# A change to a kernel

A Trainium2 kernel in raw Bass. Each change is traced through the code before it is run; then its result is given, and at the end why.

## The inputs

The reference program's inputs, by name, type and shape:

~~~text
x: float32 [32, 128, 256]
ctx_1024: float32 [32, 128, 256]
mask_BxS2_ik0: int32 [32, 128]
g_xattn: float32 [2]
g_ffn: float32 [2]
L0_xattn_W_Q: float32 [256, 256]
L0_xattn_b_Q: float32 [256]
L0_xattn_W_K: float32 [256, 256]
L0_xattn_b_K: float32 [256]
L0_xattn_W_V: float32 [256, 256]
L0_xattn_b_V: float32 [256]
L0_xattn_W_O: float32 [256, 256]
L0_xattn_b_O: float32 [256]
L0_ffn_router_w: float32 [256, 8]
L0_ffn_router_b: float32 [8]
L0_ffn_W1: float32 [8, 256, 1024]
L0_ffn_b1: float32 [8, 1024]
L0_ffn_W2: float32 [8, 1024, 256]
L0_ffn_b2: float32 [8, 256]
L1_xattn_Wq: float32 [256, 256]
L1_xattn_Wk: float32 [256, 256]
L1_xattn_Wv: float32 [256, 256]
L1_ffn_router_w: float32 [8, 256]
L1_ffn_w_gate: float32 [8, 512, 256]
L1_ffn_w_up: float32 [8, 512, 256]
L1_ffn_w_down: float32 [8, 256, 512]
~~~

## The kernel

This version passes the check below. Parts that the changes do not touch are left out, as marked.

~~~python
from contextlib import ExitStack
import numpy as np
import concourse.bass as bass
from concourse import mybir
F32 = mybir.dt.float32
F32R = mybir.dt.float32r
I32 = mybir.dt.int32
U32 = mybir.dt.uint32
ACT = mybir.ActivationFunctionType
ALU = mybir.AluOpType
AX = mybir.AxisListType
B, S, D, NH, DK = 32, 128, 256, 16, 16
T = B * S
E = 8
F0, F1 = 1024, 512
G = 4
NG = B // G
# ... lines 18 to 24 stand in the diff
JIT = 0.02
MAGIC = 0x5F3759DF
# ... lines 27 to 67 left out
    def up(self):
        self.n += 1
        return self.sem, 1
# ... lines 71 to 76 left out
    def wait_ge(self, sem, n):
        if n > self.been.get(sem.name, 0):
            self.eng.wait_ge(sem, n)
            self.been[sem.name] = n
class Part:
    def __init__(self, g, lo, hi):
        self.g, self.lo, self.hi, self.n, self.key = g, lo, hi, hi - lo, (g, lo)
        self.js, self.bs = slice(lo, hi), slice(g * G + lo, g * G + hi)
# ... lines 85 to 88 left out
PARTS = [Part(g, 0, G) for g in range(NG - 1)] + [Part(NG - 1, 0, G - 1), Part(NG - 1, G - 1, G)]
NU = 4 * B
FIRST, LAST = -21, 146
def grp(s, k):
    g, m = divmod(s - k + 16, 16)
    return g if m == 0 and 0 <= g < NG else None
# ... lines 95 to 97 left out
def program(nc, A):
    ctx = ExitStack()
    with ctx:
        def sb(name, shape, dt=F32):
            return ctx.enter_context(nc.sbuf_tensor(name, shape, dt))
        def mark(name, keys, step=1):
            return Mark(ctx.enter_context(nc.semaphore(name)), keys, step)
# ... lines 105 to 107 left out
        ys_d = [nc.dram_tensor(n, (2 * T, D), F32, kind="Internal").ap() for n in ("ys_scr", "ys1_scr")]
        cst = sb("cst", [128, NC_])
        X = sb("X", [128, B, D])
        KXR = sb("KXR", [128, 2 * 4096], F32R)
        PTR = sb("PTR", [128, 4096], F32R)
        VA = sb("VA", [128, 3, 2, NH, 17])
        WR = sb("WR", [128, 4, 2, 2, D], F32R)
        QR = sb("QR", [128, 2, 2, 2, 512], F32R)
        U1 = sb("U1", [128, W0N])
        U2 = sb("U2", [128, W0N])
# ... lines 118 to 124 stand in the diff
        rb = sb("rb", [128, E])
        bqk = sb("bqk", [128, 3, 2])
# ... lines 127 to 134 stand in the diff
        rsi = sb("rsi", [128, 2, 2, G], I32)
        mx = sb("mx", [128, 4, 4])
# ... lines 137 to 144 left out
        PX = sb("PX", [128, G, E])
        PM = sb("PM", [128, 2, G, E])
# ... lines 147 to 152 stand in the diff
        tlm = sb("tlm", [128, E, E])
        tge = sb("tge", [128, NT - E, E])
        tv = sb("tv", [128, 4, NT - E])
        tvi = sb("tvi", [128, 2, NT - E], I32)
        pdi = sb("pdi", [128, E], I32)
        KX = KXR[:, :].rearrange("p (r z m h k) -> p r z m h k", r=2, z=2, m=2, h=8)
        KXF = KXR[:, :].bitcast(F32).rearrange("p (r n) -> p r n", r=2)
# ... lines 160 to 167 stand in the diff
        b2s = XRf[:, 6 * D:8 * D].rearrange("p (r d) -> p r d", r=2)
        WS = XRf[:, 0:8 * D].rearrange("p (w t n) -> p w t n", w=4, t=2)
# ... lines 170 to 176 stand in the diff
        MI = U3[:, 3072:3584].bitcast(I32).rearrange("p (g k) -> p g k", g=G)
        MF = U3[:, 3584:4096].rearrange("p (g k) -> p g k", g=G)
        HB = U3[:, 0:4096].rearrange("p (r f n) -> p r f n", r=2, f=8)
        YF = [u[:, i * 2048:(i + 1) * 2048].rearrange("p (k g d) -> p k g d", k=2, g=G) for u in (U1, U2, U3) for i in range(2)]
        YL = U4[:, 0:8 * D].rearrange("p (r k d) -> p r k d", r=4, k=2)
# ... lines 182 to 188 stand in the diff
        oview = A["out"].rearrange("b s d -> s b d")
        xin = A["x"].rearrange("b s d -> s b d")
        def xr(g):
            return XR if g < NG - 1 else XR2
        LL = range(2)
        units = [(L, i) for L in LL for i in range(NU)]
# ... lines 195 to 199 left out
        tiles = [(L, i) for L in LL for i in range(NT)]
        NFs = (8, 4)
        hid = [(L, i, q) for L in LL for i in range(NT) for q in range(4)]
        hsp = [(L, i, q) for L in LL for i in range(NT) for q in ((0, 1, 2, 3), (1, 3))[L]]
        tile2 = [(L, i, a) for L in LL for i in range(NT) for a in range(2)]
        d_w = mark("d_w", range(8), 16)
        d_x = [mark(f"d_x{g}", [g], 16) for g in range(NG)]
        d_ctx = [mark(f"d_ctx{r}", [k for k in grps if k[1] % 2 == r], 16) for r in range(2)]
        d_mi = mark("d_mi", range(NG), 16)
# ... lines 209 to 215 stand in the diff
        d_pad = [mark(f"d_pad{x}", LL, 16) for x in range(E)]
        d_w2 = mark("d_w2", range(3), 16)
        d_yf = [mark(f"d_yf{r}", [(g, k) for g in range(NG) if g % 6 == r for k in range(2)], 16) for r in range(6)]
        d_out = mark("d_out", range(NG), 16)
        s_th, s_bq, s_ir, s_va = (mark(n, [0]) for n in ("s_th", "s_bq", "s_ir", "s_va"))
        s_kz = mark("s_kz", [(L, r) for L in LL for r in range(2)])
# ... lines 222 to 226 left out
        m_xt, m_q, m_k, m_v = (mark(n, gt2) for n in ("m_xt", "m_q", "m_k", "m_v"))
        m_ot, m_op = mark("m_ot", range(B)), mark("m_op", range(B))
        m_lt, m_lg, m_rk = mark("m_lt", prt2), mark("m_lg", prts), mark("m_rk", prts)
# ... lines 230 to 232 left out
        p_rs1 = mark("p_rs1", [k for k in grps if k[1]])
        p_rs2 = mark("p_rs2", [k for k in prts if k[1] < NG - 1])
# ... lines 235 to 258 stand in the diff
                fw = (F0, F1)[L] // 2
# ... lines 260 to 265 stand in the diff
                if s == 1 and L == 0:
                    out.append((("bo",), s_bov, (0,)))
                if L == 0 and (b := bat(s, 7)) is not None:
                    out.append((("ot", b), v_ot, (b,)))
                if L == 0 and (b := bat(s, 9)) is not None:
# ... lines 271 to 281 left out
        for L in LL:
# ... lines 283 to 286 left out
        def banks_out(w, L):
            w.wait_ge(*a_p[L, NU - 1])
            w.wait_ge(*a_pt[L, NU - 1])
            w.wait_ge(*v_on[L, B - 1])
            w.wait_ge(*a_v[L, NG - 1, 1])
# ... lines 292 to 299 stand in the diff
            (wh, wl), (xh, xl) = left, right
            e.matmul(o, wh, xh, start=first, stop=False)
            e.matmul(o, wh, xl, start=False, stop=False)
            return e.matmul(o, wl, xh, start=False, stop=done)
        def pe_proj(e, L, wi, src, m):
            ms = slice(m * 128, m * 128 + 128)
# ... lines 306 to 308 left out
        def pe_attention(e, w, L):
            if L == 1:
                experts_out(w, 0)
            for s in range(FIRST, LAST):
# ... lines 313 to 357 left out
                for h in range(2):
                    if (g := grp(s, 12 + 2 * h)) is not None:
                        w.wait_ge(*s_wl[L, 2])
                        w.wait_ge(*(a_v[L, g, 0] if h else v_q[L, g, 1]))
                        for j in range(2):
                            bs = slice((2 * h + j) * 128, (2 * h + j + 1) * 128)
# ... lines 364 to 421 left out
        def pe_turn_x(e, w, L, i):
            bank = XB[i % 2]
            w.wait_ge(*d_fx[i % 2][L, i])
            if i >= 2:
                w.wait_ge(*v_x[L, i - 2])
            for t in range(2):
# ... lines 428 to 462 stand in the diff
                e.activation(th[:, :], gt[:, :], ACT.Tanh).then_inc(*s_th(0))
            else:
                experts_out(w, 0)
                w.wait_ge(*d_w2[2])
            for i in range((4, 3)[L]):
                if i == 0:
                    w.wait_ge(*s_wq[L])
                e.activation(WR[:, i, 0], WS[:, i], ACT.Copy).then_inc(*s_wh(L, i))
            for s in range(FIRST, LAST):
# ... lines 472 to 534 left out
                for p in PARTS:
# ... lines 536 to 541 left out
                    for t in range(2):
                        if s == p.lt[t]:
# ... lines 544 to 547 left out
                            e.activation(LT[:, t, cs], BO_[:, cs], ACT.Copy).then_inc(*a_lt(*k, t))
# ... lines 549 to 556 left out
        def pad(e, w, L, x):
            w.wait_ge(*v_pd[L])
            v = e.value_load(pdi[0:1, x:x + 1], min_val=0, max_val=E * REG - TS)
# ... lines 560 to 617 stand in the diff
            e.tensor_scalar(v, mv[:, r, js, 1], EPS, None, ALU.add).then_inc(*v_c.up())
            w.wait_ge(*v_c.now)
            e.tensor_scalar(rsi[:, r, 0, js], v.bitcast(I32), 1, None, ALU.arith_shift_right).then_inc(*v_c.up())
            w.wait_ge(*v_c.now)
            return e.tensor_scalar(rsi[:, r, 1, js], rsi[:, r, 0, js], -1.0, float(MAGIC), ALU.mult, ALU.add)
        def rsqrt_steps(e, w, c, r, js, n):
            v, y, a, b = (rs[:, r, i, js] for i in range(4))
            for k in n:
                cur = y if k else rsi[:, r, 1, js].bitcast(F32)
                w.wait_ge(*c.now)
                e.tensor_tensor(a, cur, cur, ALU.mult).then_inc(*c.up())
# ... lines 629 to 637 left out
        def dve_rests(e, w, L, s):
            bank4 = BK[:, :].rearrange("p (b k) -> p b k", b=G)
            for m in range(2):
                if (g := grp(s, 2 * m)) is not None:
                    w.wait_ge(*a_k[L, g, m])
                    hi = KT[:, g % 2, :, 0, m].bitcast(F32)
# ... lines 644 to 652 left out
            for m in range(2):
                if (g := grp(s, 8 + 2 * m)) is not None:
                    w.wait_ge(*a_q[L, g, m])
                    hi, lo = (QR[:, g % 2, z, m].rearrange("p (b k) -> p b k", b=G) for z in range(2))
# ... lines 657 to 722 left out
        def dve_gates2(e, w, L, p):
            k, js = (L,) + p.key, p.js
            w.wait_ge(*a_gx[k])
            if L == 0:
                e.tensor_scalar(rt[:, 2, js, 0], rt[:, 1, js, 0], 1.0, None, ALU.add).then_inc(*v_c.up())
                w.wait_ge(*v_c.now)
                e.reciprocal(GA[:, 0, 0, p.bs], rt[:, 2, js, 0]).then_inc(*v_c.up())
                w.wait_ge(*v_c.now)
                e.tensor_tensor(GA[:, 0, 1, p.bs], GA[:, 0, 0, p.bs], rt[:, 1, js, 0], ALU.mult).then_inc(*v_c.up())
                return
            for z in range(2):
                f, x_ = rt[:, 2 + 3 * z, js], rt[:, 3 + 3 * z, js]
                e.tensor_tensor(x_, x_, f, ALU.mult).then_inc(*v_c.up())
                w.wait_ge(*v_c.now)
                e.tensor_reduce(rt[:, 7, js, z], x_, AX.X, ALU.add).then_inc(*v_c.up())
                w.wait_ge(*v_c.now)
                e.reciprocal(GA[:, 1, z, p.bs], rt[:, 7, js, z]).then_inc(*v_c.up())
        def dve_rank2(e, w, L, p):
# ... lines 741 to 749 stand in the diff
                w.wait_ge(*v_c.now)
                e.tensor_tensor(CR[:, b + 1], CR[:, b], BO_[:, 32 + j * E:32 + (j + 1) * E], ALU.add).then_inc(*v_c.up())
            w.wait_ge(*v_c.now)
            e.tensor_tensor(PX[:, js], BO_[:, 0:n * E].rearrange("p (g e) -> p g e", g=n), CR[:, p.bs], ALU.add).then_inc(*v_c.up())
            w.wait_ge(*v_c.now)
            e.tensor_tensor(PX[:, js], PX[:, js], cst[:, C_REG:C_REG + n * E].rearrange("p (g e) -> p g e", g=n), ALU.add).then_inc(*v_c.up())
            w.wait_ge(*v_c.now)
            for z in range(2):
                e.tensor_tensor(PM[:, z, js], MM[:, z, js], PX[:, js], ALU.mult).then_inc(*v_c.up())
            w.wait_ge(*v_c.now)
            e.tensor_reduce(PF[:, :, js], PM[:, :, js, :], AX.X, ALU.add).then_inc(*v_c.up())
# ... lines 761 to 764 left out
        def dve_attention(e, w, L):
# ... lines 766 to 779 left out
            for s in range(FIRST, LAST):
                if (b := bat(s, 6)) is not None:
# ... lines 782 to 789 left out
                    e.tensor_tensor(ON[:, b % 2].rearrange("p (h d) -> p h d", h=NH), o[:, :, 0:16],
                                    rec[:, b % 2, :, None].to_broadcast([128, NH, 16]), ALU.mult).then_inc(*v_on(L, b))
                    if L == 1:
                        w.wait_ge(*v_on[1, b])
                        e.scalar_tensor_tensor(X[:, b], ON[:, b % 2], th[:, 1:2], X[:, b], ALU.mult, ALU.add).then_inc(*v_xup(1, b))
                dve_rests(e, w, L, s - 1)
                if 0 <= s + 3 < NU:
# ... lines 797 to 800 left out
                    e.tensor_reduce(mx[:, i % 4], SB_[i % 3][:, :].rearrange("p (h k) -> p h k", h=4), AX.X, ALU.min).then_inc(*v_mx(L, i))
                if L == 1:
# ... lines 803 to 815 stand in the diff
                        w.wait_ge(*(v_yl[b] if L else d_x[g][g]))
                        e.bn_stats(st6[:, 0, j], X[:, b]).then_inc(*v_c.up())
# ... lines 818 to 821 left out
                if (g := grp(s, 2)) is not None:
                    dve_rsqrt_start(e, w, 0, slice(0, G)).then_inc(*v_st1(L, g))
                    if g == 0:
                        w.wait_ge(*v_st1[L, 0])
                        rsqrt_steps(e, w, v_c, 0, slice(0, G), (0, 1, 2)).then_inc(*v_c.up())
# ... lines 827 to 884 left out
        def dve_lists(e, w, L):
# ... lines 886 to 907 left out
            e.tensor_reduce(tv[:, 1], tge[:, :, :], AX.X, ALU.add).then_inc(*v_c.up())
            w.wait_ge(*v_c.now)
            e.tensor_tensor(tge[:, :, :], tge[:, :, :], tl[:, 0:1, :].to_broadcast([128, NT - E, E]), ALU.mult).then_inc(*v_c.up())
            w.wait_ge(*v_c.now)
            e.tensor_reduce(tv[:, 2], tge[:, :, :], AX.X, ALU.add).then_inc(*v_c.up())
            w.wait_ge(*v_c.now)
            e.tensor_tensor(tv[:, 3], tv[:, 0], tv[:, 2], ALU.subtract).then_inc(*v_c.up())
            w.wait_ge(*v_c.now)
            e.tensor_scalar(tv[:, 2], tv[:, 1], float(REG), float(TS), ALU.mult, ALU.add).then_inc(*v_c.up())
            w.wait_ge(*v_c.now)
            e.scalar_tensor_tensor(tv[:, 3], tv[:, 3], float(TS), tv[:, 2], ALU.mult, ALU.add).then_inc(*v_c.up())
            w.wait_ge(*v_c.now)
# ... lines 920 to 972 stand in the diff
            for r in range(2):
                e.memset(KXF[:, r], 0.0).then_inc(*s_kz(L, r))
            if L == 0:
                e.memset(VA[:, :, :, :, 16:17], 1.0).then_inc(*s_va(0))
            for s in range(FIRST, LAST):
# ... lines 978 to 989 stand in the diff
                        rsqrt_steps(e, w, p_c, 0, slice(0, G), (0, 1, 2)).then_inc(*p_rs1(L, g))
                if L == 1 and (g := grp(s, 5)) is not None:
# ... lines 992 to 994 left out
                    e.tensor_scalar(MF, MI, -NEG_R, NEG_R, ALU.mult, ALU.add).then_inc(*p_mf(g))
                if L == 0 and (b := bat(s, 6)) is not None:
                    w.wait_ge(*s_bov[0])
                    w.wait_ge(*v_ln1[0, b // G])
                    e.tensor_tensor(X[:, b], X[:, b], bo[:, :], ALU.add).then_inc(*p_xb(b))
                for p in PARTS:
# ... lines 1001 to 1004 left out
                    if s == p.e0 + 4:
                        w.wait_ge(*v_xr[k])
                        for z in range(2):
                            tok = cst[:, C_TOK + z * B + p.bs.start:C_TOK + z * B + p.bs.stop]
                            ins = e.tensor_scalar(xr(g)[:, z, p.js, D:D + 1].rearrange("p g o -> p (g o)"), tok, 1.0, None, ALU.mult)
                        ins.then_inc(*p_tok(*k))
# ... lines 1011 to 1050 stand in the diff
                w.wait_ge(*v_tl[L])
            else:
                w.wait_ge(*d_pad[i][L])
            if i >= 2:
                w.wait_ge(*m_x[L, i - 2])
                w.wait_ge(*v_xi[L, i - 2])
            if i == E:
                for x in range(E):
# ... lines 1059 to 1074 stand in the diff
            if L == 0:
                sp_load_x(e, 0)
                for n, (dst, src) in enumerate((
                        (WS[:, :, :, :], A["w_qkvo"]), (cst[:, :], A["consts"]), (bqk[:, :, :], A["b_qkv"]),
                        (gt[:, 0:2], A["g_xattn"].partition_broadcast(128)), (gt[:, 2:4], A["g_ffn"].partition_broadcast(128)),
                        (bo[:, :], A["L0_xattn_b_O"].partition_broadcast(128)), (rw[:, :, :, :], A["rw"]),
                        (rb[:, :], A["L0_ffn_router_b"].partition_broadcast(128)))):
                    e.dma_start(dst, src).then_inc(*d_w(n))
            else:
                w.wait_ge(*v_y[0, NT - 1, 1])
                for n, name in enumerate(("Wq", "Wk", "Wv")):
                    e.dma_start(WS[:, n], A["L1_xattn_" + name].rearrange("(t p) n -> p t n", p=128)).then_inc(*d_w2(n))
                experts_out(w, 0)
            for s in range(FIRST, LAST):
# ... lines 1089 to 1099 left out
                if L == 1:
                    for j in range(G):
                        if (g := grp(s, -5 + j)) is not None:
# ... lines 1103 to 1105 left out
                            e.dma_start(YL[:, b % 2], ys_d[0].rearrange("(k b p) d -> p b k d", k=2, p=128)[:, b]).then_inc(*d_yl[b % 2](b))
                if (b := bat(s, -8)) is not None:
# ... lines 1108 to 1112 left out
                    for h in range(8):
                        hs = slice(16 * h, 16 * h + 16)
                        e.dma_start(KX[hs, v, :, :, h, :].rearrange("p z m k -> p (z m) k").bitcast(F32),
                                    KT[hs, g % 2, j].rearrange("p z m k -> p (z m) k").bitcast(F32)).then_inc(*d_k[v](L, b, h))
# ... lines 1117 to 1123 stand in the diff
                lo = 0 if g < NG - 1 else G - 1
                w.wait_ge(*d_sc[g % 2][L, g, lo, 1, G - 1])
            w.wait_ge(*v_xup[L, B - 1])
            if L == 0:
# ... lines 1128 to 1143 stand in the diff
            w = Once(e)
            for L in LL:
# ... lines 1146 to 1149 left out
            for g in range(NG):
                if g >= 6:
                    w.wait_ge(*v_yf[g - 6])
                for k in range(2):
                    e.dma_start(YF[g % 6][:, k], ysv[:, k, g * G:(g + 1) * G]).then_inc(*d_yf[g % 6](g, k))
        @block.gpsimd
        def _(e):
            w = Once(e)
# ... lines 1158 to 1168 stand in the diff
            for L in LL:
                act_attention(e, w, L)
                act_experts(e, w, L)
            for g in range(NG):
                w.wait_ge(*v_yf[g])
                e.dma_start(oview[:, g * G:(g + 1) * G, :], X[:, g * G:(g + 1) * G, :]).then_inc(*d_out(g))
            w.wait_ge(*d_out[NG - 1])
        @block.vector
        def _(e):
            w = Once(e)
            for L in LL:
# ... lines 1180 to 1194 stand in the diff
            for L in LL:
                pe_attention(e, w, L)
# ... lines 1197 to 1232 left out
~~~

## The check

Each version is built for the chip and then run in the instruction-level simulator with its race detector on. The run must end, and the outputs must be finite and agree with the reference within bounds. A version can fail by a data race, a semaphore race, a deadlock, NaN or inf, wrong values, a read of memory that it has not written, or a refusal by the build. The simulator fills memory that was never written with NaN and refuses most reads of bytes that still belong to an earlier tile.

## Change 1, to the kernel above

~~~diff
--- before.py
+++ after.py
@@ -18,7 +18,7 @@
 TS = 256
 REG = T + TS
 NT = (2 * T - E) // TS + E
-ROW = D + 2
+ROW = D + 1
 W0N = 2 * F0 + 8 * D + 8
 W1N = 2 * 2 * F1 + 4 * D
 EPS = 1e-5
@@ -118,7 +118,7 @@
         U3 = sb("U3", [128, 4096])
         XR = sb("XR", [128, 2, G, ROW])
         OT = sb("OT", [128, 2, 2, 2, 128], F32R)
-        U4 = sb("U4", [128, 4 * ROW + 4 * D])
+        U4 = sb("U4", [128, 4 * ROW + 4 * D + 4])
         MK = sb("MK", [128, 2, G, 128], F32R)
         IR = sb("IR", [128, 128], F32R)
         rw = sb("rw", [128, 2, 2, E])
@@ -127,8 +127,8 @@
         bo = sb("bo", [128, D])
         gt = sb("gt", [128, 4])
         th = sb("th", [128, 4])
-        xi = sb("xi", [128, 2, 2], I32)
-        xg = sb("xg", [128, 2, 2])
+        xi = sb("xi", [128, 4, 2], I32)
+        b1s = sb("b1s", [128, 2, 8])
         st6 = sb("st6", [128, 2, G, 6])
         mv = sb("mv", [128, 2, G, 2])
         rs = sb("rs", [128, 2, 4, G])
@@ -147,6 +147,7 @@
         PF = sb("PF", [128, 2, G])
         PI = sb("PI", [128, 2, 2, G], I32)
         GA = sb("GA", [128, 2, 2, B])
+        GT = sb("GT", [128, 2, 2, B])
         CR = sb("CR", [128, B + 1, E])
         tl = sb("tl", [128, 4, E])
         tli = sb("tli", [128, 2, E], I32)
@@ -160,8 +161,7 @@
         XS = QR[:, 0, :, 0, :]
         WH = KXR[:, 0:4096]
         WL = KXR[:, 4096:8192]
-        HH = PTR[:, 0:2048].rearrange("p (f n) -> p f n", f=8)
-        HL = PTR[:, 2048:4096].rearrange("p (f n) -> p f n", f=8)
+        HS = [v.rearrange("p (z f n) -> p z f n", z=2, f=8) for v in (PTR[:, 0:4096], WR[:, :, :, :, :].rearrange("p w z t n -> p (w z t n)"))]
         XT = PTR[:, 0:2048].rearrange("p (z t n) -> p z t n", z=2, t=2)
         CT = PTR[:, 2048:4096].rearrange("p (z t n) -> p z t n", z=2, t=2)
         XRf = XR[:, :, :, :].rearrange("p k g d -> p (k g d)")
@@ -170,7 +170,7 @@
         KT = U1[:, 0:4096].bitcast(F32R).rearrange("p (r b z m k) -> p r b z m k", r=2, b=G, z=2, m=2)
         LT = U2[:, 0:1024].rearrange("p (t n) -> p t n", t=2)
         XN = U2[:, 1024:2048].rearrange("p (g d) -> p g d", g=G)
-        XR2 = U2[:, 2040:4104].rearrange("p (k g d) -> p k g d", k=2, g=G)
+        XR2 = U2[:, 2048:2048 + 2 * G * ROW].rearrange("p (k g d) -> p k g d", k=2, g=G)
         CX = U2[:, 2048:4096].rearrange("p (r t n) -> p r t n", r=2, t=2)
         PB = U3[:, 0:1536].rearrange("p (r h k) -> p r h k", r=3, h=4)
         PT = U3[:, 1536:3072].rearrange("p (r h k) -> p r h k", r=3, h=4)
@@ -182,7 +182,6 @@
         ON = U4[:, 4 * D:6 * D].rearrange("p (r d) -> p r d", r=2)
         xt = U4[:, 0:4 * ROW].rearrange("p (r a d) -> p r a d", r=2, a=2)
         yo = U4[:, 4 * ROW:4 * ROW + 4 * D].rearrange("p (r a d) -> p r a d", r=2, a=2)
-        WB = [U1, U2]
         PS = [ctx.enter_context(nc.psum_tensor(f"ps{i}", [128, 512], F32)) for i in range(8)]
         SB_, PTB, OB, BK, BO_, HBK, YB, XB = PS[0:3], PS[3:5], PS[5], PS[6], PS[7], PS[0:4], PS[4:6], PS[6:8]
         ident = cst[:, C_ID:C_ID + 128]
@@ -209,7 +208,8 @@
         d_k = [mark(f"d_k{r}", [(L, b, h) for L, b in bats if b % 2 == r for h in range(8)], 16) for r in range(2)]
         d_yl = [mark(f"d_yl{r}", [b for b in range(B) if b % 2 == r], 16) for r in range(2)]
         d_sc = [mark(f"d_sc{r}", [(L,) + p.key + (z, j) for L in LL for p in PARTS if p.g % 2 == r for z in range(2) for j in range(p.lo, p.hi)], 16) for r in range(2)]
-        d_fw = [mark(f"d_fw{r}", [k for k in tiles if k[1] % 2 == r], 16) for r in range(2)]
+        d_fw = [mark(f"d_fw{n}", tiles, 16) for n in range(4)]
+        d_b1 = [mark(f"d_b1{r}", [i for i in range(NT) if i % 2 == r], 16) for r in range(2)]
         d_fx = [mark(f"d_fx{r}", [k for k in tiles if k[1] % 2 == r], 16) for r in range(2)]
         d_b2 = [mark(f"d_b2{r}", [i for i in range(NT) if i % 2 == r], 16) for r in range(2)]
         d_fy = [mark(f"d_fy{r}", [k for k in tile2 if k[1] % 2 == r], 16) for r in range(2)]
@@ -235,24 +235,22 @@
         p_mf, v_mk = mark("p_mf", range(NG)), mark("v_mk", range(NG))
         v_on, v_xup = mark("v_on", bats), mark("v_xup", bats)
         p_xb, a_ot, v_ot = (mark(n, range(B)) for n in ("p_xb", "a_ot", "v_ot"))
-        p_yl, v_yl = mark("p_yl", range(G, B)), mark("v_yl", range(B))
+        v_yl = mark("v_yl", range(B))
         v_rs2, v_xr, a_xr, p_tok, v_lg, v_sel, v_ga1, a_gx, v_ga, v_pi = (
             mark(n, prts) for n in ("v_rs2", "v_xr", "a_xr", "p_tok", "v_lg", "v_sel", "v_ga1", "a_gx", "v_ga", "v_pi"))
         a_lt = mark("a_lt", prt2)
         v_pd, v_tl = mark("v_pd", LL), mark("v_tl", LL)
         m_x, a_x, v_x, v_xi = (mark(n, tiles) for n in ("m_x", "a_x", "v_x", "v_xi"))
-        m_h, a_h, v_h = mark("m_h", hid), mark("a_h", hid), mark("v_h", hsp)
+        m_h, a_h, a_hh, v_h = mark("m_h", hid), mark("a_h", hid), mark("a_hh", hsp), mark("v_h", hsp)
         v_hm = mark("v_hm", [k[1:] for k in hid if k[0] == 1])
         m_dn, v_y = mark("m_dn", tile2), mark("v_y", [k for k in tile2 if k[0] == 0])
-        a_y = mark("a_y", tile2)
-        wparts = [(L, i, n) for L in LL for i in range(NT) for n in range(4)]
-        a_w = mark("a_w", wparts)
-        v_w = mark("v_w", [k for k in wparts if k[2] in (1, 2)])
-        p_w = mark("p_w", [k for k in wparts if k[2] in (0, 3)])
-        p_yf, v_yf = mark("p_yf", range(NG)), mark("v_yf", range(NG))
+        a_y = mark("a_y", [k for k in tile2 if k[0] == 1])
+        m_y = (v_y, a_y)
+        a_w = [mark(f"a_w{n}", tiles) for n in range(4)]
+        v_w1, v_w2, p_w0, p_w3 = (mark(n, tiles) for n in ("v_w1", "v_w2", "p_w0", "p_w3"))
+        l_w = (p_w0, v_w1, v_w2, p_w3)
+        v_yf = mark("v_yf", range(NG))
         v_c, p_c = chain("v_c"), chain("p_c")
-        def w_low(L, i, n):
-            return (v_w if n in (1, 2) else p_w)[L, i, n]
         def w_cols(L, wb, n):
             nf, o2 = NFs[L], (2 * F0, 4 * F1)[L]
             if n < 2:
@@ -260,6 +258,10 @@
                 return wb[:, 0:o2].rearrange("p (q f) -> p q f", q=o2 // (2 * fw))[:, :, n * fw:(n + 1) * fw]
             half = nf * D // 2
             return wb[:, o2 + (n - 2) * half:o2 + (n - 1) * half]
+        def w_raw(L, n):
+            if n < 2:
+                return U1[:, n * 1024:(n + 1) * 1024].rearrange("p (q f) -> p q f", q=(2, 4)[L])
+            return U1[:, n * 1024:n * 1024 + NFs[L] * D // 2]
         def bank7(L):
             out = []
             for s in range(FIRST, LAST):
@@ -292,8 +294,9 @@
             w.wait_ge(*v_pi[(L,) + PARTS[-1].key])
         def experts_out(w, L):
             w.wait_ge(*m_dn[L, NT - 1, 1])
-            w.wait_ge(*a_y[L, NT - 1, 1])
+            w.wait_ge(*m_y[L][L, NT - 1, 1])
             w.wait_ge(*v_h[L, NT - 1, 3])
+            w.wait_ge(*p_w3[L, NT - 1])
             w.wait_ge(*d_fy[(NT - 1) % 2][L, NT - 1, 1])
             w.wait_ge(*d_fy[NT % 2][L, NT - 2, 1])
         def three(e, o, left, right, first, done):
@@ -428,35 +431,41 @@
                 for a in range(2):
                     ins = e.transpose(bank[:, t * 256 + a * 128:t * 256 + (a + 1) * 128], xt[:, i % 2, a, t * 128:(t + 1) * 128], ident)
             ins.then_inc(*m_x(L, i))
+        def pe_up(e, w, L, i):
+            w.wait_ge(*v_x[L, i])
+            for q in range(4):
+                w.wait_ge(*l_w[q // 2][L, i])
+                if i:
+                    w.wait_ge(*(v_hm[i - 1, q] if L else a_h[0, i - 1, q]))
+                for z in range(2):
+                    f = q if L else 2 * q + z
+                    for t in range(2):
+                        c = t * (F0, F1)[L] + f * 128 + z * L * 2 * F1
+                        ins = three(e, HBK[q][:, z * 256:z * 256 + 256], (WH[:, c:c + 128], WL[:, c:c + 128]),
+                                    (XS[:, 0, t * 256:t * 256 + 256], XS[:, 1, t * 256:t * 256 + 256]), t == 0, t == 1)
+                ins.then_inc(*m_h(L, i, q))
+        def pe_down(e, w, L, i):
+            nf, o2 = NFs[L], (2 * F0, 4 * F1)[L]
+            if i:
+                w.wait_ge(*m_y[L][L, i - 1, 1])
+            for f in range(nf):
+                w.wait_ge(*v_h[L, i, f | 1 if L else f // 2])
+                w.wait_ge(*l_w[2 + 2 * f // nf][L, i])
+                for a in range(2):
+                    hs, c = slice(a * 128, a * 128 + 128), o2 + f * D
+                    ins = three(e, YB[a][:, 0:D], (HS[i % 2][:, 0, f, hs], HS[i % 2][:, 1, f, hs]), (WH[:, c:c + D], WL[:, c:c + D]), f == 0, f == nf - 1)
+                if f % (nf // 2) == nf // 2 - 1:
+                    ins.then_inc(*m_dn(L, i, 2 * f // nf))
         def pe_experts(e, w, L):
             banks_out(w, L)
-            nf, o2 = NFs[L], (2 * F0, 4 * F1)[L]
             pe_turn_x(e, w, L, 0)
             for i in range(NT):
-                w.wait_ge(*v_x[L, i])
-                for q in range(4):
-                    w.wait_ge(*w_low(L, i, q // 2))
-                    if i:
-                        w.wait_ge(*(v_hm[i - 1, q] if L else a_h[0, i - 1, q]))
-                    for z in range(2):
-                        f = q if L else 2 * q + z
-                        for t in range(2):
-                            c = t * (F0, F1)[L] + f * 128 + z * L * 2 * F1
-                            ins = three(e, HBK[q][:, z * 256:z * 256 + 256], (WH[:, c:c + 128], WL[:, c:c + 128]),
-                                        (XS[:, 0, t * 256:t * 256 + 256], XS[:, 1, t * 256:t * 256 + 256]), t == 0, t == 1)
-                    ins.then_inc(*m_h(L, i, q))
+                pe_up(e, w, L, i)
                 if i + 1 < NT:
                     pe_turn_x(e, w, L, i + 1)
                 if i:
-                    w.wait_ge(*(v_y if L == 0 else a_y)[L, i - 1, 1])
-                for f in range(nf):
-                    w.wait_ge(*v_h[L, i, f | 1 if L else f // 2])
-                    w.wait_ge(*w_low(L, i, 2 + 2 * f // nf))
-                    for a in range(2):
-                        hs, c = slice(a * 128, a * 128 + 128), o2 + f * D
-                        ins = three(e, YB[a][:, 0:D], (HH[:, f, hs], HL[:, f, hs]), (WH[:, c:c + D], WL[:, c:c + D]), f == 0, f == nf - 1)
-                    if f % (nf // 2) == nf // 2 - 1:
-                        ins.then_inc(*m_dn(L, i, 2 * f // nf))
+                    pe_down(e, w, L, i - 1)
+            pe_down(e, w, L, NT - 1)
         def act_attention(e, w, L):
             if L == 0:
                 w.wait_ge(*d_w[7])
@@ -560,58 +569,68 @@
             e.dma_start(xs_d[L][bass.ds(v, TS), :].rearrange("(a p) d -> p a d", a=2),
                         cst[:, C_PAD:C_PAD + ROW][:, None, :].to_broadcast([128, 2, ROW])).then_inc(*d_pad[x](L))
         def act_w(e, w, L, i, n):
-            w.wait_ge(*d_fw[i % 2][L, i])
-            e.activation(w_cols(L, WH, n), w_cols(L, WB[i % 2], n), ACT.Copy).then_inc(*a_w(L, i, n))
+            w.wait_ge(*d_fw[n][L, i])
+            if i:
+                w.wait_ge(*(m_h[L, i - 1, 2 * n + 1] if n < 2 else m_dn[L, i - 1, n - 2]))
+            e.activation(w_cols(L, WH, n), w_raw(L, n), ACT.Copy).then_inc(*a_w[n](L, i))
         def act_turn_x(e, w, L, i):
             w.wait_ge(*m_x[L, i])
             if i:
                 w.wait_ge(*m_h[L, i - 1, 3])
             e.activation(XS[:, 0], XB[i % 2][:, :], ACT.Copy).then_inc(*a_x(L, i))
+        def act_y(e, w, i):
+            w.wait_ge(*m_dn[1, i, 1])
+            if i >= 2:
+                w.wait_ge(*d_fy[i % 2][1, i - 2, 1])
+            for a in range(2):
+                e.activation(yo[:, i % 2, a], YB[a][:, 0:D], ACT.Copy).then_inc(*a_y(1, i, a))
+        def act_hidden(e, w, L, i, q):
+            r = i % 2
+            w.wait_ge(*m_h[L, i, q])
+            if i >= 2:
+                w.wait_ge(*v_h[L, i - 2, q | 1 if L else q])
+            if L == 0:
+                w.wait_ge(*d_b1[r][i])
+                for z in range(2):
+                    f = 2 * q + z
+                    ins = e.activation(HB[:, r, f], HBK[q][:, z * 256:z * 256 + 256], ACT.Relu, bias=b1s[:, r, f:f + 1])
+                ins.then_inc(*a_h(0, i, q))
+            else:
+                e.activation(HB[:, r, q], HBK[q][:, 0:256], ACT.Silu).then_inc(*a_h(1, i, q))
+        def act_hidden_high(e, w, L, i, q):
+            r, f = i % 2, (2 * q, q - 1)[L]
+            w.wait_ge(*(v_hm[i, q] if L else a_h[0, i, q]))
+            if i >= 2:
+                w.wait_ge(*m_dn[L, i - 2, 1])
+            e.activation(HS[r][:, 0, f:f + 2], HB[:, r, f:f + 2], ACT.Copy).then_inc(*a_hh(L, i, q))
         def act_experts(e, w, L):
-            nf = NFs[L]
             for x in range(1, 4):
                 pad(e, w, L, x)
             w.wait_ge(*m_s[L, NU - 1])
-            for n in range(4):
-                act_w(e, w, L, 0, n)
+            act_w(e, w, L, 0, 0)
+            act_w(e, w, L, 0, 1)
             w.wait_ge(*m_t[L, NU - 1])
             w.wait_ge(*m_av[L, NU - 1])
             act_turn_x(e, w, L, 0)
             for i in range(NT):
-                r = i % 2
+                if L == 1 and i >= 2:
+                    act_y(e, w, i - 2)
                 if i:
-                    for n in (2, 3):
-                        w.wait_ge(*m_dn[L, i - 1, n - 2])
-                        act_w(e, w, L, i, n)
+                    act_w(e, w, L, i - 1, 3)
                 for q in range(4):
-                    w.wait_ge(*m_h[L, i, q])
-                    if i >= 2:
-                        w.wait_ge(*v_h[L, i - 2, 3])
-                    if L == 0:
-                        b1 = WB[r][:, 2 * F0 + 8 * D:2 * F0 + 8 * D + 8]
-                        for z in range(2):
-                            f = 2 * q + z
-                            ins = e.activation(HB[:, r, f], HBK[q][:, z * 256:z * 256 + 256], ACT.Relu, bias=b1[:, f:f + 1])
-                    else:
-                        ins = e.activation(HB[:, r, q], HBK[q][:, 0:256], ACT.Silu)
-                    ins.then_inc(*a_h(L, i, q))
+                    act_hidden(e, w, L, i, q)
                     if q == 1 and i + 1 < NT:
-                        w.wait_ge(*m_h[L, i, 1])
                         act_w(e, w, L, i + 1, 0)
+                    if L == 0 or q % 2:
+                        act_hidden_high(e, w, L, i, q)
                 if i + 1 < NT:
                     act_turn_x(e, w, L, i + 1)
                     act_w(e, w, L, i + 1, 1)
-                w.wait_ge(*v_xi[L, i])
-                for a in range(2):
-                    if i >= 2 and a == 0 and L == 1:
-                        w.wait_ge(*d_fy[r][L, i - 2, 1])
-                    if L == 0:
-                        w.wait_ge(*v_y[0, i, a])
-                        ins = e.activation(yo[:, r, a], yo[:, r, a], ACT.Copy, scale=xg[:, r, a:a + 1])
-                    else:
-                        w.wait_ge(*m_dn[L, i, 1])
-                        ins = e.activation(yo[:, r, a], YB[a][:, 0:D], ACT.Copy, scale=xg[:, r, a:a + 1])
-                    ins.then_inc(*a_y(L, i, a))
+                act_w(e, w, L, i, 2)
+            act_w(e, w, L, NT - 1, 3)
+            if L == 1:
+                act_y(e, w, NT - 2)
+                act_y(e, w, NT - 1)
         def dve_rsqrt_start(e, w, r, js):
             v = rs[:, r, 0, js]
             w.wait_ge(*v_c.now)
@@ -741,9 +760,7 @@
             k, js, n = (L,) + p.key, p.js, p.n
             w.wait_ge(*v_c.now)
             w.wait_ge(*s_th[0])
-            for z in range(2):
-                ins = e.tensor_scalar(xr(p.g)[:, z, js, D + 1:D + 2].rearrange("p g o -> p (g o)"), GA[:, L, z, p.bs], th[:, 2 + L:3 + L], None, ALU.mult)
-            ins.then_inc(*v_ga(*k))
+            e.tensor_scalar(GT[:, L, :, p.bs], GA[:, L, :, p.bs], th[:, 2 + L:3 + L], None, ALU.mult).then_inc(*v_ga(*k))
             w.wait_ge(*m_rk[k])
             for j in range(n):
                 b = p.bs.start + j
@@ -803,13 +820,10 @@
                     for j in range(G):
                         if (g := grp(s, -3 + j)) is not None:
                             b = g * G + j
-                            if b < G:
-                                w.wait_ge(*d_yl[b % 2][b])
-                                e.tensor_tensor(YL[:, b % 2, 0], YL[:, b % 2, 0], YL[:, b % 2, 1], ALU.add).then_inc(*v_c.up())
-                                w.wait_ge(*v_c.now)
-                            else:
-                                w.wait_ge(*p_yl[b])
-                            e.tensor_tensor(X[:, b], X[:, b], YL[:, b % 2, 0], ALU.add).then_inc(*v_yl(b))
+                            w.wait_ge(*d_yl[b % 2][b])
+                            e.scalar_tensor_tensor(X[:, b], YL[:, b % 2, 0], GT[:, 0, 0, b:b + 1], X[:, b], ALU.mult, ALU.add).then_inc(*v_c.up())
+                            w.wait_ge(*v_c.now)
+                            e.scalar_tensor_tensor(X[:, b], YL[:, b % 2, 1], GT[:, 0, 1, b:b + 1], X[:, b], ALU.mult, ALU.add).then_inc(*v_yl(b))
                 for j in range(G):
                     if (g := grp(s, -2 + j)) is not None:
                         b = g * G + j
@@ -920,53 +934,48 @@
             e.tensor_copy(tvi[:, 0], tv[:, 1]).then_inc(*v_c.up())
             e.tensor_copy(tvi[:, 1], tv[:, 3]).then_inc(*v_tl(L))
         def low_w(e, w, L, i, n):
-            w.wait_ge(*a_w[L, i, n])
+            w.wait_ge(*a_w[n][L, i])
             hi = w_cols(L, WH, n).bitcast(F32)
-            e.tensor_tensor(w_cols(L, WL, n), w_cols(L, WB[i % 2], n), hi, ALU.subtract).then_inc(*(v_w if n in (1, 2) else p_w)(L, i, n))
+            e.tensor_tensor(w_cols(L, WL, n), w_raw(L, n), hi, ALU.subtract).then_inc(*l_w[n](L, i))
         def dve_turn_x(e, w, L, i):
+            w.wait_ge(*a_x[L, i])
+            e.tensor_tensor(XS[:, 1], XB[i % 2][:, :], XS[:, 0].bitcast(F32), ALU.subtract).then_inc(*v_x(L, i))
+            if i >= 4:
+                w.wait_ge(*d_fy[i % 2][L, i - 4, 1])
+            e.tensor_copy(xi[:, i % 4], xt[:, i % 2, :, D]).then_inc(*v_xi(L, i))
+        def dve_y(e, w, i):
+            w.wait_ge(*m_dn[0, i, 1])
+            w.wait_ge(*d_b2[i % 2][i])
+            if i >= 2:
+                w.wait_ge(*d_fy[i % 2][0, i - 2, 1])
+            for a in range(2):
+                e.tensor_tensor(yo[:, i % 2, a], YB[a][:, 0:D], b2s[:, i % 2], ALU.add).then_inc(*v_y(0, i, a))
+        def dve_hidden(e, w, L, i, q):
             r = i % 2
-            w.wait_ge(*a_x[L, i])
-            e.tensor_tensor(XS[:, 1], XB[r][:, :], XS[:, 0].bitcast(F32), ALU.subtract).then_inc(*v_x(L, i))
-            if i >= 2:
-                w.wait_ge(*d_fy[r][L, i - 2, 1])
-                w.wait_ge(*a_y[L, i - 2, 1])
-            e.tensor_copy(xi[:, r], xt[:, r, :, D])
-            e.tensor_copy(xg[:, r], xt[:, r, :, D + 1]).then_inc(*v_xi(L, i))
+            if L == 1:
+                w.wait_ge(*a_h[1, i, q])
+                e.tensor_tensor(HB[:, r, q], HB[:, r, q], HBK[q][:, 256:512], ALU.mult).then_inc(*v_hm(i, q))
+                if q % 2 == 0:
+                    return
+            f = (2 * q, q - 1)[L]
+            w.wait_ge(*a_hh[L, i, q])
+            e.tensor_tensor(HS[r][:, 1, f:f + 2], HB[:, r, f:f + 2], HS[r][:, 0, f:f + 2].bitcast(F32), ALU.subtract).then_inc(*v_h(L, i, q))
         def dve_experts(e, w, L):
             dve_lists(e, w, L)
-            for n in (1, 2):
-                low_w(e, w, L, 0, n)
+            low_w(e, w, L, 0, 1)
             dve_turn_x(e, w, L, 0)
             for i in range(NT):
-                r = i % 2
-                if i:
-                    low_w(e, w, L, i, 2)
+                if L == 0 and i >= 2:
+                    dve_y(e, w, i - 2)
                 for q in range(4):
-                    if L == 1:
-                        w.wait_ge(*a_h[1, i, q])
-                        e.tensor_tensor(HB[:, r, q], HB[:, r, q], HBK[q][:, 256:512], ALU.mult).then_inc(*v_hm(i, q))
-                        if q % 2 == 0:
-                            continue
-                        w.wait_ge(*v_hm[i, q])
-                        f = q - 1
-                    else:
-                        w.wait_ge(*a_h[0, i, q])
-                        f = 2 * q
-                    if i:
-                        w.wait_ge(*m_dn[L, i - 1, 1])
-                    e.tensor_copy(HH[:, f:f + 2], HB[:, r, f:f + 2]).then_inc(*v_c.up())
-                    w.wait_ge(*v_c.now)
-                    e.tensor_tensor(HL[:, f:f + 2], HB[:, r, f:f + 2], HH[:, f:f + 2].bitcast(F32), ALU.subtract).then_inc(*v_h(L, i, q))
+                    dve_hidden(e, w, L, i, q)
                 if i + 1 < NT:
                     dve_turn_x(e, w, L, i + 1)
                     low_w(e, w, L, i + 1, 1)
-                if L == 0:
-                    w.wait_ge(*m_dn[0, i, 1])
-                    w.wait_ge(*d_b2[r][i])
-                    if i >= 2:
-                        w.wait_ge(*d_fy[r][0, i - 2, 1])
-                    for a in range(2):
-                        e.tensor_tensor(yo[:, r, a], YB[a][:, 0:D], b2s[:, r], ALU.add).then_inc(*v_y(0, i, a))
+                low_w(e, w, L, i, 2)
+            if L == 0:
+                dve_y(e, w, NT - 2)
+                dve_y(e, w, NT - 1)
         def pool_attention(e, w, L):
             if L == 1:
                 experts_out(w, 0)
@@ -978,12 +987,6 @@
                 if (g := grp(s, -2)) is not None:
                     w.wait_ge(*a_ct[L, g])
                     e.tensor_tensor(CT[:, 1], CX[:, g % 2], CT[:, 0].bitcast(F32), ALU.subtract).then_inc(*p_ct(L, g))
-                if L == 1:
-                    for j in range(G):
-                        if (g := grp(s, -3 + j)) is not None and g:
-                            b = g * G + j
-                            w.wait_ge(*d_yl[b % 2][b])
-                            e.tensor_tensor(YL[:, b % 2, 0], YL[:, b % 2, 0], YL[:, b % 2, 1], ALU.add).then_inc(*p_yl(b))
                 if (g := grp(s, 2)) is not None:
                     if g:
                         w.wait_ge(*v_st1[L, g])
@@ -1011,40 +1014,45 @@
                     for n, (z, j) in enumerate((z, j) for z in range(2) for j in range(p.lo, p.hi)):
                         if s == p.e1 + p.d[2] + n // 2:
                             w.wait_ge(*v_pi[k])
-                            w.wait_ge(*v_ga[k])
                             w.wait_ge(*a_xr[k])
                             w.wait_ge(*p_tok[k])
                             e.indirect_dma_start(xs_d[L], bass.IndirectOffsetOnAxis(ap=PI[:, g % 2, z, j:j + 1], axis=0),
                                                  xr(g)[:, z, j, :], None).then_inc(*d_sc[g % 2](L, g, p.lo, z, j))
+        def pool_y(e, w, L, i):
+            r = i % 2
+            w.wait_ge(*v_xi[L, i])
+            if i:
+                w.wait_ge(*d_fy[1 - r][L, i - 1, 1])
+            for a in range(2):
+                w.wait_ge(*m_y[L][L, i, a])
+                e.indirect_dma_start(ys_d[L], bass.IndirectOffsetOnAxis(ap=xi[:, i % 4, a:a + 1], axis=0), yo[:, r, a, :], None,
+                                     bounds_check=2 * T - 1, oob_is_err=False).then_inc(*d_fy[r](L, i, a))
         def pool_experts(e, w, L):
-            for n in (0, 3):
-                low_w(e, w, L, 0, n)
+            low_w(e, w, L, 0, 0)
             for i in range(NT):
-                r = i % 2
                 if i:
-                    low_w(e, w, L, i, 3)
+                    low_w(e, w, L, i - 1, 3)
+                if i >= 2:
+                    pool_y(e, w, L, i - 2)
                 if i + 1 < NT:
                     low_w(e, w, L, i + 1, 0)
-                w.wait_ge(*v_xi[L, i])
-                for a in range(2):
-                    w.wait_ge(*a_y[L, i, a])
-                    if a:
-                        w.wait_ge(*d_fy[r][L, i, 0])
-                    elif i:
-                        w.wait_ge(*d_fy[1 - r][L, i - 1, 1])
-                    e.indirect_dma_start(ys_d[L], bass.IndirectOffsetOnAxis(ap=xi[:, r, a:a + 1], axis=0), yo[:, r, a, :], None,
-                                         bounds_check=2 * T - 1, oob_is_err=False).then_inc(*d_fy[r](L, i, a))
-        def sp_fetch(e, w, L, i):
-            r = i % 2
-            if i >= E:
-                w.wait_ge(*v_tl[L])
+            low_w(e, w, L, NT - 1, 3)
+            for i in (NT - 2, NT - 1):
+                pool_y(e, w, L, i)
+        def sp_expert(e, w, L, i):
+            if i < E:
+                return i
+            w.wait_ge(*v_tl[L])
+            return e.value_load(tvi[0:1, 0, i - E:i - E + 1], min_val=0, max_val=E - 1)
+        def sp_fetch(e, w, L, i, n, v):
+            if i:
+                w.wait_ge(*l_w[n][L, i - 1])
+            src = A[("wpack0", "wpack1")[L]][bass.ds(v, 1)].rearrange("e p n -> p (e n)")
+            e.dma_start(w_raw(L, n), w_cols(L, src, n)).then_inc(*d_fw[n](L, i))
+        def sp_fetch_b1(e, w, i, v):
             if i >= 2:
-                w.wait_ge(*v_w[L, i - 2, 2])
-                w.wait_ge(*p_w[L, i - 2, 3])
-                if L == 0:
-                    w.wait_ge(*a_h[0, i - 2, 3])
-            v = i if i < E else e.value_load(tvi[0:1, 0, i - E:i - E + 1], min_val=0, max_val=E - 1)
-            e.dma_start(WB[r][:, 0:(W0N, W1N)[L]], A[("wpack0", "wpack1")[L]][bass.ds(v, 1)].rearrange("e p n -> p (e n)")).then_inc(*d_fw[r](L, i))
+                w.wait_ge(*a_h[0, i - 2, 3])
+            e.dma_start(b1s[:, i % 2], A["wpack0"][bass.ds(v, 1)].rearrange("e p n -> p (e n)")[:, 2 * F0 + 8 * D:W0N]).then_inc(*d_b1[i % 2](i))
         def sp_fetch_x(e, w, L, i):
             r = i % 2
             if i >= E:
@@ -1059,16 +1067,10 @@
                     w.wait_ge(*d_pad[x][L])
             v = i * REG if i < E else e.value_load(tvi[0:1, 1, i - E:i - E + 1], min_val=0, max_val=E * REG - TS)
             e.dma_start(xt[:, r], xs_d[L][bass.ds(v, TS), :].rearrange("(a p) d -> p a d", a=2)).then_inc(*d_fx[r](L, i))
-        def sp_fetch_b2(e, w, L, i):
-            if L:
-                return
-            r = i % 2
-            if i >= E:
-                w.wait_ge(*v_tl[L])
+        def sp_fetch_b2(e, w, i, v):
             if i >= 2:
                 w.wait_ge(*v_y[0, i - 2, 1])
-            v = i if i < E else e.value_load(tvi[0:1, 0, i - E:i - E + 1], min_val=0, max_val=E - 1)
-            e.dma_start(b2s[:, r], A["L0_ffn_b2"][bass.ds(v, 1)].rearrange("e n -> (e n)").partition_broadcast(128)).then_inc(*d_b2[r](i))
+            e.dma_start(b2s[:, i % 2], A["L0_ffn_b2"][bass.ds(v, 1)].rearrange("e n -> (e n)").partition_broadcast(128)).then_inc(*d_b2[i % 2](i))
         def sp_load_x(e, g):
             e.dma_start(X[:, g * G:(g + 1) * G, :], xin[:, g * G:(g + 1) * G, :]).then_inc(*d_x[g](g))
         def sp_attention(e, w, L):
@@ -1117,7 +1119,8 @@
                 if s == 121:
                     for b in (B - 2, B - 1):
                         w.wait_ge(*d_k[b % 2][L, b, 7])
-                    sp_fetch(e, w, L, 0)
+                    for n in range(4):
+                        sp_fetch(e, w, L, 0, n, 0)
         def sp_experts(e, w, L):
             pad(e, w, L, 0)
             for g in (NG - 2, NG - 1):
@@ -1128,16 +1131,29 @@
                 w.wait_ge(*m_ot[B - 1])
             for i in range(2):
                 sp_fetch_x(e, w, L, i)
-                sp_fetch_b2(e, w, L, i)
-            w.wait_ge(*m_xt[L, NG - 1, 1])
-            w.wait_ge(*m_lg[(L,) + PARTS[-1].key])
-            sp_fetch(e, w, L, 1)
+            if L == 0:
+                sp_fetch_b1(e, w, 0, 0)
+            for n in range(2):
+                sp_fetch(e, w, L, 1, n, 1)
             for x in range(4, E):
                 pad(e, w, L, x)
-            for i in range(2, NT):
-                sp_fetch(e, w, L, i)
-                sp_fetch_x(e, w, L, i)
-                sp_fetch_b2(e, w, L, i)
+            for i in range(NT):
+                if i + 2 < NT:
+                    sp_fetch_x(e, w, L, i + 2)
+                if i + 1 < NT:
+                    v = sp_expert(e, w, L, i + 1)
+                    if L == 0:
+                        sp_fetch_b1(e, w, i + 1, v)
+                if L == 0:
+                    sp_fetch_b2(e, w, i, sp_expert(e, w, L, i))
+                if i:
+                    sp_fetch(e, w, L, i, 3, sp_expert(e, w, L, i))
+                if i + 2 < NT:
+                    v = sp_expert(e, w, L, i + 2)
+                    for n in range(2):
+                        sp_fetch(e, w, L, i + 2, n, v)
+                if i + 1 < NT:
+                    sp_fetch(e, w, L, i + 1, 2, sp_expert(e, w, L, i + 1))
         block = ctx.enter_context(nc.Block())
         @block.sync
         def _(e):
@@ -1158,11 +1174,6 @@
             for L in LL:
                 pool_attention(e, w, L)
                 pool_experts(e, w, L)
-            for g in range(NG):
-                w.wait_ge(*d_yf[g % 6][g, 1])
-                for j in range(G - 1):
-                    ins = e.tensor_tensor(YF[g % 6][:, 0, j], YF[g % 6][:, 0, j], YF[g % 6][:, 1, j], ALU.add)
-                ins.then_inc(*p_yf(g))
         @block.scalar
         def _(e):
             w = Once(e)
@@ -1180,15 +1191,15 @@
                 dve_attention(e, w, L)
                 dve_experts(e, w, L)
             for g in range(NG):
-                y = YF[g % 6]
-                w.wait_ge(*d_yf[g % 6][g, 1])
-                e.tensor_tensor(y[:, 0, G - 1], y[:, 0, G - 1], y[:, 1, G - 1], ALU.add).then_inc(*v_c.up())
-                w.wait_ge(*p_yf[g])
-                for j in range(G):
-                    if j == G - 1:
+                for k in range(2):
+                    w.wait_ge(*d_yf[g % 6][g, 1])
+                    if k:
                         w.wait_ge(*v_c.now)
-                    ins = e.tensor_tensor(X[:, g * G + j], X[:, g * G + j], y[:, 0, j], ALU.add)
-                ins.then_inc(*v_yf(g))
+                    for j in range(G):
+                        b = g * G + j
+                        ins = e.scalar_tensor_tensor(X[:, b], YF[g % 6][:, k, j], GT[:, 1, k, b:b + 1], X[:, b], ALU.mult, ALU.add)
+                        if j == G - 1:
+                            ins.then_inc(*(v_yf(g) if k else v_c.up()))
         @block.tensor
         def _(e):
             w = Once(e)
~~~

### Trace

1. Hunks in order.
- `ROW` 258 to 257; `U4` stays 2056 words.
- `xi` gets 4 slots; `xg` goes; `b1s`, `GT` are new.
- `HH`/`HL` become `HS[0]` on `PTR`, `HS[1]` on `WR`.
- `XR2` moves to `U2[2048:4104]`; `WB` goes.
- Marks: `d_fw[0..3]`, `d_b1`, `a_hh`, `a_w[0..3]`, `l_w`, `m_y`; `p_yl`, `p_yf` go.
- `w_raw`: four weight parts in `U1`; `experts_out` adds `p_w3`.
- PE runs `pe_down` one tile late; ACT writes the high half of `HS`.
- The gate goes to `GT` and is applied when `YL`/`YF` are added to `X`.
- DVE, Pool and SP expert loops are reordered; `pool_y` drops the wait between its two scatters.

2. Do the views fit? `NT` = 8184//256 + 8 = 39. `XR` holds 2·4·257 = 2056 words, `WS` needs 2048. `YL` needs 2048 of 2056, `yo` ends at 2052. `XR2` ends at 4104 = `W0N`. `WR` is 4·2·2·256 = 4096 = 2·8·256. `w_cols` gives [2,512] for L=0 and [4,256] for L=1 at n<2, as does `w_raw`; at n≥2 both give 1024 or 512, ending at 3072 = `W1N` for L=1. SBUF grows by about 0.5 KiB. The declaration of `xs_d` and the contents at `C_PAD` are left out.

3. Is `WR` free for `HS[1]`? First write: `act_hidden_high` at i=1, behind `m_h[L,1,q]`. The Trainium skill, TensorE page, states that matmuls complete in program order, so every projection reading `WR` is done. Layer 1 rewrites `WR[:, i, 0]` behind `experts_out(w, 0)`, which holds `m_dn[0,38,1]` and `v_h[0,38,3]`. It reloads only parts 0 to 2; the `op` steps, which read part 3, stand under `L == 0`. `PTR` is covered likewise, plus `m_av`. Both aliases are ordered.

4. Does `HS` rotate safely? High half of tile i waits `m_dn[L,i-2,1]`; the low half waits `a_hh[L,i,q]`; `pe_down` waits `v_h`, which follows `a_hh`. `HB[:, r]` is rewritten behind `v_h[L,i-2,q|1 or q]`, which follows both readers. For L=1, q=1: `f` = 0, the copy reads `HB` 0:2 behind `v_hm[i,1]`, on the in-order DVE queue after `v_hm[i,0]`. For L=0 the copy waits on ACT's own `a_h`. The ACT Copy into F32R has the form of `act_w`.

5. Weights, single-buffered per part. Chain: `sp_fetch` waits `l_w[n][i-1]`, `act_w` waits `d_fw[n][i]` and the last PE reader, `low_w` waits `a_w[n][i]`, PE waits `l_w`. For L=0, q=0,1 read columns 0:512 of each t block, part 0, released by `m_h[i-1,1]`; part 1 by `m_h[i-1,3]`. For L=1, `c` = t·512 + q·128 + z·1024, part q//2 again. Parts 2, 3 are released by `m_dn[i-1,0]`, `m_dn[i-1,1]`. Each `d_fw[n]` has one DMA in flight. The fetch at `s == 121` follows the `d_k` waits on `KT`, and in layer 1 also `experts_out`. No part is overwritten early.

6. Can the loops lock? Take i=5 for L=0.
- PE: up(5), turn(6), down(4). up(5) needs `p_w0[5]` (Pool trip 4) and `v_w1[5]`, `v_x[5]` (DVE trip 4). down(4) needs `v_y[3,1]` (head of DVE trip 5), `v_w2[4]` (end of DVE trip 4), `p_w3[4]` (head of Pool trip 5).
- ACT trip 5: `act_w(4,3)` needs `m_dn[3,1]`, issued before up(5), and `d_fw[3][4]` from SP trip 4. `act_w(6,0)` needs `d_fw[0][6]`, SP trip 4. `act_w(5,2)` needs `m_dn[4,0]`, which needs nothing later on ACT.
- DVE trip 5: `dve_y(3)` needs `d_b2[3]` (SP trip 3), `d_fy[1,1]` (Pool trip 3). `dve_turn_x(6)` needs `d_fy[2,1]` (Pool trip 4).
- SP trip 5: `v_xi[5]`, `a_h[4,3]`, `v_y[3,1]`, `p_w3[4]`, `p_w0[6]`, `v_w1[6]`, `v_w2[5]`; their DMAs (`d_b1[5]`, `d_fx[6]`, `d_fw[2][5]`) were issued in trip 4.
Prologue: `sp_fetch(1,0)` waits `p_w0[0]`, which needs only the `s == 121` fetch and ACT's pads. Tail: `act_w(38,3)` needs `m_dn[37,1]` and SP trip 38; down(38) needs `v_y[37,1]`, from `dve_y(NT-2)`. For L=1 `act_y(i-2)` stands at the head of ACT trip i in the same role. Every wait points backwards, and each mark is incremented in key order.

7. PSUM. `HBK[q]` is refilled behind `a_h[0,i-1,q]` or `v_hm[i-1,q]`; DVE reads it only after `a_h`. `YB` is refilled behind `m_y[L][L,i-1,1]` and read behind `m_dn[i,1]`; a=0 and a=1 use banks 4 and 5, one group each. `XB` waits `v_x[i-2]`. No bank has two engines at once.

8. Small buffers. `xi[:, i % 4]` is rewritten behind `d_fy[i-4,1]`. `yo` behind `d_fy[i-2,1]` in both `dve_y` and `act_y`. `b1s` is written by `sp_fetch_b1` for 0 in the prologue and i+1 in the loop, behind `a_h[0,i-2,3]`, and read behind `d_b1`. `b2s` now loads for all i from 0, behind `v_y[0,i-2,1]`. Each is written before its first read.

9. The two scatters of `pool_y` are now in flight together on `d_fy[r]`. Semaphore: the Trainium skill, DMA page, warns that two DMAs on one semaphore can meet a partial count. After the change every wait names key `a = 1`, the full +32, and Pool itself waits for tile i-1, earlier for i-2, before incrementing again. Memory: do both halves write one `ys_d` row? A tile is 256 consecutive rows of `xs_d`, each carrying its own index from `C_TOK + z * B + b`, so real rows differ; pad rows go through `bounds_check=2 * T - 1, oob_is_err=False`. The pad index and the range of surplus tiles are in lines left out. Across tiles the wait on `d_fy[1 - r][L, i - 1, 1]` remains. On the printed lines the writes are disjoint.

10. Removed waits. `v_ga` guarded column D+1 of `XR`, which no longer exists. `m_xt` and `m_lg` guarded the weight load into `U2`, which is gone. `p_yl` and `p_yf` go with their Pool adds. `GT` is written and read on DVE, with `v_c` waits on later instructions between. The wait directly before each `YL` load is left out.

11. Values. Before: yo = (y + b2)·GA·th, then both k summed into `X`. Now yo = y + b2, and `X` += `YL[k]`·`GT[0,k,b]`, with `v_c.now` between the two updates; k in `(k b p)` matches z. The final loop does the same with `GT[:, 1, k]`. All operands of these updates of `X` start at partition 0 in SBUF. The result differs only by rounding.

12. Weighing. No certain fault was found. The riskiest new access is the pair of unserialised scatters into `ys_d`, closed by distinct row indices and by `w.wait_ge(*d_fy[1 - r][L, i - 1, 1])` across tiles; if it fails, a data race is the likely form. A build refusal over added semaphores or value loads ranks below. The forecast is a pass.

Verdict before the run: it passes the check (chance of passing: 66 in 100).

### Result

The version passed the check. It also gave the right result on a Trainium2 chip.

## Why change 1 passed

A near version failed with a data race:

~~~text
RaceCondition: Single-core race (core 0)
WRITE(ys_scr) without proper synchronization with prior op WRITE(ys_scr) that updates d_fy1 to 560, but this WRITE only waited on d_fy1 >= 544. Both are SDMA packets (numbered per (queue, engine) ring, over the whole run, in the order their producers registered them): prior is packet #134 on SWDGE queue 0 (qPoolDynamic) engine 0; current is packet #136 on SWDGE queue 0 (qPoolDynamic) engine 0: same ring (engine 0), but no packet from #134 up to (not including) #136 carries DMB or WB, and a bit on the later packet itself orders nothing before it. Remedy: DMB or WB on the earlier packet (or one  [cut]
[cut]
~~~

From that version to this one:

~~~diff
--- before.py
+++ after.py
@@ -1022,4 +1022,6 @@
             r = i % 2
             w.wait_ge(*v_xi[L, i])
+            if i:
+                w.wait_ge(*d_fy[1 - r][L, i - 1, 1])
             for a in range(2):
                 w.wait_ge(*m_y[L][L, i, a])
~~~

The weakest place is the scatter into `ys_d` in `pool_y`. The change drops the wait between a tile's two scatters and keeps one across tiles: `w.wait_ge(*d_fy[1 - r][L, i - 1, 1])`.

The near version lacks that line. `d_fy1` counts odd tiles, two scatters each, 16 apiece, and `ys_scr` is layer 0. So 560 = 35·16 is tile 35, a=0, and 544 = 34·16 is tile 33, a=1.

Without the line, tile 36 learns of `d_fy1` only through DVE: `v_y` for tile 36 follows `dve_y` for tile 35, which waited for tile 33, 544. The later write is one of tile 36's, since the other candidates drop out below; a=0 fits the packet numbers, two on (#134, #136). Tile 37 inherits 576. Tile 35, a=1 is still unordered in the passing version and raises no race.

With the line, tile 36 waits for 576, which covers 560.

The rule comes from the Trainium skill, "DMA: Bandwidth & Descriptors": the writes of two DMAs on one engine and queue are not ordered, and the ordering a kernel author has is the completion semaphore. The message agrees: the two packets share a ring, but no packet from #134 up to #136 carries DMB or WB, so the ring does not order them.

The message shows two scatters, of tiles 35 and 36 by the count above, writing the same bytes. The likely reason is surplus tiles that repeat rows, but the tile list is partly left out. What the near version does on a chip: not run.

The trace in hindsight. Steps 9 and 12 decided it: both name the scatters into `ys_d` and the kept wait on tile i-1.

One false phrase is in step 6: `p_w0[0]` "needs only the `s == 121` fetch and ACT's pads". It also needs `w.wait_ge(*m_s[L, NU - 1])`, which stands before `act_w(e, w, L, 0, 0)`. This adds no cycle. Step 2's "ending at 3072" holds for `w_cols` only: for L=1 `w_raw` puts part 3 at `U1[:, 3072:3584]`, which still fits in the 4104 words of `U1`.

Step 9's "the writes are disjoint" rested on left-out lines (pad index, surplus tiles). The pass settles it for a tile's two halves on these inputs. Across tiles the near run shows overlap, so the wait is needed. Steps 2 and 10 also rested on left-out lines. The pass settles the build doubt over added semaphores and value loads.

To carry over. When waits between indirect scatters into one DRAM tensor are thinned, check every pair whose wait is gone: either the indices are distinct, or the issuing engine is still ordered after the earlier scatter's completion. Count the waits inherited through buffer reuse, since with the two alternating slots of `yo` they reach tile i-2 and not tile i-1.
